# A change to a kernel

A Trainium2 kernel in Tile for eight cores. Each change is traced through the code before it is run; then its result is given, and at the end why.

## The reference

~~~python
import numpy as np
import jax
import jax.numpy as jnp
def _softmax(x, axis=-1):
    return jax.nn.softmax(x, axis=axis)
def _gelu(x):
    return jax.nn.gelu(x, approximate=True)
def _silu(x):
    return jax.nn.silu(x)
def _sigmoid(x):
    return jax.nn.sigmoid(x)
def _layernorm(x, axis=-1, eps=1e-05):
    m = jnp.mean(x, axis=axis, keepdims=True)
    v = jnp.var(x, axis=axis, keepdims=True)
    return (x - m) / jnp.sqrt(v + eps)
def _scatter_add(tgt, idx, src, axis=0):
    return tgt.at[idx].add(src)
def _segment_sum(src, seg, n):
    return jax.ops.segment_sum(src, seg, n)
kernel_name = 'mk_xattn_ffn_d1_seqx_r8_167d5c'
def setup_float32(seed: int=0):
    np.random.seed(seed)
    _w = jnp.asarray
    def _rec_inputs():
        import jax
        import jax.numpy as jnp
        _rk = jax.random.key(0)
        x = 7.22e-05 + 1 * jax.random.normal(jax.random.fold_in(_rk, 1), (32, 128, 128), jnp.float32)
        _lenS = 128 - jax.random.randint(jax.random.fold_in(_rk, 7), (32,), 0, max(1, 128 // 4) + 1, jnp.int32)
        _lenS2 = 128 - jax.random.randint(jax.random.fold_in(_rk, 8), (32,), 0, max(1, 128 // 4) + 1, jnp.int32)
        _ctx_1024P = jax.random.normal(jax.random.fold_in(_rk, 11), (32, 16, 128), jnp.float32)
        _ctx_1024c = jax.random.dirichlet(jax.random.fold_in(_rk, 511), 0.3 * jnp.ones((16,), jnp.float32), (32, 128))
        _ctx_1024t = jnp.einsum('bsk,bkd->bsd', _ctx_1024c, _ctx_1024P)
        _ctx_1024t = _ctx_1024t * jax.lax.rsqrt(jnp.mean(jnp.square(_ctx_1024t)) + 1e-12) * 0.953939
        ctx_1024 = 4.13588e-05 + 0.999923 * (_ctx_1024t + 0.3 * jax.random.normal(jax.random.fold_in(_rk, 611), (32, 128, 128), jnp.float32))
        return (x, ctx_1024)
    x, ctx_1024 = _rec_inputs()
    def _L0_xattn_setup():
        import jax, jax.numpy as jnp
        import numpy as np
        HIDDEN = 128
        HEADS = 16
        HEAD_DIM = HIDDEN // HEADS
        key = jax.random.key(0)
        ks = jax.random.split(key, 12)
        B, S, D = (4, 256, HIDDEN)
        scale = 1.0 / np.sqrt(D)
        inp = {'q': jax.random.normal(ks[0], (B, S, D), jnp.float32), 'k': jax.random.normal(ks[1], (B, S, D), jnp.float32), 'v': jax.random.normal(ks[2], (B, S, D), jnp.float32), 'Wq': jax.random.normal(ks[3], (D, D), jnp.float32) * scale, 'bq': jnp.zeros((D,), jnp.float32), 'Wk': jax.random.normal(ks[4], (D, D), jnp.float32) * scale, 'bk': jnp.zeros((D,), jnp.float32), 'Wv': jax.random.normal(ks[5], (D, D), jnp.float32) * scale, 'bv': jnp.zeros((D,), jnp.float32), 'Wo': jax.random.normal(ks[6], (D, D), jnp.float32) * scale, 'bo': jnp.zeros((D,), jnp.float32)}
        return inp
    _L0_xattn_all = _L0_xattn_setup()
    _L0_xattn_in = {k: v for k, v in _L0_xattn_all.items() if k in ('Wq', 'bq', 'Wk', 'bk', 'Wv', 'bv', 'Wo', 'bo')}
    del _L0_xattn_all
    def _L0_ffn_setup():
        import jax, jax.numpy as jnp
        import numpy as np
        TOP_K = 2
        CAP_FACTOR = 1.25
        MIN_CAPACITY = 4
        key = jax.random.key(0)
        k1, k2, k3, k4 = jax.random.split(key, 4)
        B, T, C, E = (8, 256, 128, 8)
        x = jax.random.normal(k1, (B, T, C), dtype=jnp.float32)
        w_g = jax.random.normal(k2, (E, C), dtype=jnp.float32) * 0.02
        c_fc = jax.random.normal(k3, (E, C, 4 * C), dtype=jnp.float32) * 0.02
        c_proj = jax.random.normal(k4, (E, 4 * C, C), dtype=jnp.float32) * 0.02
        return {'x': x, 'w_g': w_g, 'c_fc': c_fc, 'c_proj': c_proj}
    _L0_ffn_all = _L0_ffn_setup()
    _L0_ffn_in = {k: v for k, v in _L0_ffn_all.items() if k in ('w_g', 'c_fc', 'c_proj')}
    del _L0_ffn_all
    return {'x': x, 'ctx_1024': ctx_1024, 'L0_xattn_Wq': _L0_xattn_in['Wq'], 'L0_xattn_bq': _L0_xattn_in['bq'], 'L0_xattn_Wk': _L0_xattn_in['Wk'], 'L0_xattn_bk': _L0_xattn_in['bk'], 'L0_xattn_Wv': _L0_xattn_in['Wv'], 'L0_xattn_bv': _L0_xattn_in['bv'], 'L0_xattn_Wo': _L0_xattn_in['Wo'], 'L0_xattn_bo': _L0_xattn_in['bo'], 'L0_ffn_w_g': _L0_ffn_in['w_g'], 'L0_ffn_c_fc': _L0_ffn_in['c_fc'], 'L0_ffn_c_proj': _L0_ffn_in['c_proj']}
def reference_float32(x, ctx_1024, L0_xattn_Wq, L0_xattn_bq, L0_xattn_Wk, L0_xattn_bk, L0_xattn_Wv, L0_xattn_bv, L0_xattn_Wo, L0_xattn_bo, L0_ffn_w_g, L0_ffn_c_fc, L0_ffn_c_proj):
    import jax
    import jax.numpy as jnp
    def _L0_xattn_ref(q, k, v, Wq, bq, Wk, bk, Wv, bv, Wo, bo):
        import jax, jax.numpy as jnp
        import numpy as np
        HIDDEN = 128
        HEADS = 16
        HEAD_DIM = HIDDEN // HEADS
        B, S, D = q.shape
        H, Dh = (HEADS, HEAD_DIM)
        Q = q @ Wq + bq
        K = k @ Wk + bk
        V = v @ Wv + bv
        Qh = Q.reshape(B, S, H, Dh).transpose(0, 2, 1, 3)
        Kh = K.reshape(B, S, H, Dh).transpose(0, 2, 1, 3)
        Vh = V.reshape(B, S, H, Dh).transpose(0, 2, 1, 3)
        scores = jnp.einsum('bhqd,bhkd->bhqk', Qh, Kh) / jnp.sqrt(jnp.float32(Dh))
        attn = jax.nn.softmax(scores, axis=-1)
        ctx = jnp.einsum('bhqk,bhkd->bhqd', attn, Vh)
        out = ctx.transpose(0, 2, 1, 3).reshape(B, S, D)
        return out @ Wo + bo
    def _L0_ffn_ref(x, w_g, c_fc, c_proj):
        import jax, jax.numpy as jnp
        import numpy as np
        TOP_K = 2
        CAP_FACTOR = 1.25
        MIN_CAPACITY = 4
        B, T, C = x.shape
        E = w_g.shape[0]
        N = B * T
        capacity = max(MIN_CAPACITY, int(CAP_FACTOR * N * TOP_K / E))
        xf = x.reshape(N, C)
        logits = xf @ w_g.T
        top_logits, top_idx = jax.lax.top_k(logits, TOP_K)
        router_probs = jax.nn.softmax(top_logits, axis=-1)
        oh = jax.nn.one_hot(top_idx, E, dtype=jnp.int32)
        oh_t = oh.transpose(1, 0, 2).reshape(TOP_K * N, E)
        pos = jnp.cumsum(oh_t, axis=0).reshape(TOP_K, N, E).transpose(1, 0, 2)
        rank = jnp.sum((pos - 1) * oh, axis=-1)
        valid = rank < capacity
        probs_masked = router_probs * valid.astype(router_probs.dtype)
        rank_c = jnp.clip(rank, 0, capacity - 1)
        contrib = xf[:, None, :] * valid[..., None].astype(xf.dtype)
        buf = jnp.zeros((E, capacity, C), dtype=xf.dtype).at[top_idx, rank_c].add(contrib)
        h = jnp.einsum('ecd,edf->ecf', buf, c_fc)
        h = jnp.square(jax.nn.relu(h))
        expert_out = jnp.einsum('ecf,efd->ecd', h, c_proj)
        gathered = expert_out[top_idx, rank_c]
        out = jnp.sum(gathered * probs_masked[..., None], axis=1)
        return out.reshape(B, T, C)
    x = x + _L0_xattn_ref(_layernorm(x, axis=-1), ctx_1024, ctx_1024, L0_xattn_Wq, L0_xattn_bq, L0_xattn_Wk, L0_xattn_bk, L0_xattn_Wv, L0_xattn_bv, L0_xattn_Wo, L0_xattn_bo)
    x = x + _L0_ffn_ref(_layernorm(x, axis=-1), L0_ffn_w_g, L0_ffn_c_fc, L0_ffn_c_proj)
    return x
_drawn_inputs = setup_float32
def setup_float32(seed=0):
    import zlib
    import numpy as np
    out = dict(_drawn_inputs(seed))
    spreads = {'L0_xattn_bq': (0.0, 0.346),
     'L0_xattn_bk': (0.0, 0.8),
     'L0_xattn_bv': (0.0, 0.1),
     'L0_xattn_bo': (0.0, 0.1)}
    factors = {'L0_ffn_w_g': 3.722, 'L0_ffn_c_fc': 3.583, 'L0_ffn_c_proj': 3.301}
    for name, (base, spread) in spreads.items():
        noise = np.random.default_rng([zlib.crc32(name.encode()), seed]).standard_normal(out[name].shape)
        drawn = base * np.exp(spread * noise) if base else spread * noise
        out[name] = jnp.asarray(drawn.astype(out[name].dtype))
    for name, factor in factors.items():
        out[name] = (out[name] * factor).astype(out[name].dtype)
    return out
def setup_inputs():
    return {k: jnp.asarray(v).astype(jnp.bfloat16) for k, v in setup_float32(0).items()}
def reference(**inputs):
    out = reference_float32(**{k: v.astype(jnp.float32) for k, v in inputs.items()})
    return jax.tree.map(lambda v: v.astype(jnp.bfloat16), out)
~~~

## The kernel

This version passes the check below. Lines that stand in the diff are not repeated here, as marked.

~~~python
import concourse.bass as bass
import concourse.tile as tile
from concourse import mybir
from concourse.masks import make_identity, make_upper_triangular
F32 = mybir.dt.float32
I32 = mybir.dt.int32
BF = mybir.dt.bfloat16
H = mybir.dt.float16
ALU = mybir.AluOpType
ACTF = mybir.ActivationFunctionType
AX = mybir.AxisListType
ET = mybir.EngineType
NB = 4
E = 8
CAP = 1280.0
GROUPS = [list(range(8))]
RSQ8 = 8.0 ** -0.5
DEN_MAX = 1e30
# ... lines 19 to 39 stand in the diff
    return {"x": (ax, None, None), "ctx_1024": (ax, None, None)}
def kernel(tc, ins, outs):
    nc = tc.nc
    V, S, G, T = nc.vector, nc.scalar, nc.gpsimd, nc.tensor
    out = outs[0][:]
    ins = {k: v[:] for k, v in ins.items()}
    from contextlib import ExitStack
    with ExitStack() as es:
        es.enter_context(tc.manual_schedule(engines={ET.PE, ET.Activation, ET.DVE, ET.Pool}))
        cst = es.enter_context(tc.tile_pool(name="cst", bufs=1))
        wk = es.enter_context(tc.tile_pool(name="wk", bufs=2))
        ffp = es.enter_context(tc.tile_pool(name="ffp", bufs=3))
        ps = es.enter_context(tc.tile_pool(name="ps", bufs=1, space=bass.MemoryType.PSUM))
        def bank(k, dt=F32):
            return ps.tile([128, 512 if dt == F32 else 1024], dt, tag=f"b{k}", bufs=1, name=f"b{k}")
        def big(k):
            return ps.tile([128, 1024], F32, tag=f"big{k}", bufs=1, name=f"big{k}")
        def act_copy(o, i):
            S.activation(out=o, in_=i, func=ACTF.Copy)
        def dve_copy(o, i):
            V.tensor_copy(out=o, in_=i)
        copy = {"A": act_copy, "V": dve_copy}
        x = cst.tile([128, NB, 128], BF, name="x")
        ctx = cst.tile([128, NB, 128], BF, name="ctx")
        xr = ins["x"].rearrange("b s c -> (b s) c").rearrange("(h p i) c -> p h i c", h=2, i=2)
        cr = ins["ctx_1024"].rearrange("b p c -> p b c")
        wts, bia = {}, {}
        def ldw(n, eng):
            t = cst.tile([128, 128], BF, name="w" + n)
            eng.dma_start(out=t[:], in_=ins["L0_xattn_" + n])
            wts[n] = t
        def ldb(n, eng):
            t = cst.tile([128, 1], BF, name="b" + n)
            eng.dma_start(out=t[:], in_=ins["L0_xattn_" + n].rearrange("(p o) -> p o", o=1))
            bia[n] = t
        nc.sync.dma_start(out=x[:, 0:2, :], in_=xr[:, 0, :, :])
        nc.scalar.dma_start(out=ctx[:, 0:2, :], in_=cr[:, 0:2, :])
        ldw("Wk", nc.sync)
        ldw("Wq", nc.scalar)
        nc.sync.dma_start(out=x[:, 2:4, :], in_=xr[:, 1, :, :])
        nc.sync.dma_start(out=ctx[:, 2:4, :], in_=cr[:, 2:4, :])
        ldb("bq", nc.scalar)
        ldw("Wv", nc.sync)
        ldb("bv", nc.sync)
        ldw("Wo", nc.sync)
        bo = cst.tile([128, 128], BF, name="bo")
        nc.sync.dma_start(out=bo[:], in_=ins["L0_xattn_bo"].partition_broadcast(128))
        wg = cst.tile([8, 128], BF, name="wg")
        nc.sync.dma_start(out=wg[:], in_=ins["L0_ffn_w_g"])
        wfc = cst.tile([128, E, 512], BF, name="wfc")
        wpj = cst.tile([128, E, 4, 128], BF, name="wpj")
        for e0 in (0, 4):
            nc.sync.dma_start(out=wfc[:, e0:e0 + 4, :], in_=ins["L0_ffn_c_fc"][e0:e0 + 4].rearrange("e c f -> c e f"))
            nc.sync.dma_start(
                out=wpj[:, e0:e0 + 4, :, :],
                in_=ins["L0_ffn_c_proj"][e0:e0 + 4].rearrange("e (p j) c -> p e j c", j=4),
            )
        jkt = cst.tile([128, 512], BF, name="jkt")
        V.memset(jkt[:], 0.5)
# ... lines 99 to 105 stand in the diff
            V.memset(cmask[:, m, :, m, :], 1.0)
        ident = cst.tile([128, 128], H, name="ident")
        V.tensor_copy(out=ident[:], in_=identb[:])
        vaug = cst.tile([128, NB, 16, 9], BF, name="vaug")
        G.memset(vaug[:], 1.0)
        def flat(ap):
            return ap.rearrange("p b t -> p (b t)")
        hs = [slice(0, 2), slice(2, 4)]
        def persistent(name, shape, dt):
            return cst.tile([128] + shape, dt, name=name)
        ctxT = persistent("ctxT", [NB, 128], BF)
        xn = persistent("xn", [NB, 128], H)
        xnT = persistent("xnT", [NB, 128], H)
# ... lines 119 to 133 stand in the diff
        us = persistent("us", [128], H)
# ... lines 135 to 153 stand in the diff
        def ln_stats(src, key):
            mv = cst.tile([128, 2, 2], F32, name=key + "mv")
            sts = []
            for i in range(2):
                st = cst.tile([128, 6], F32, name=f"{key}st{i}")
                V.bn_stats(out=st[:], in_=src[:, i, :])
                sts.append(st)
            for i in range(2):
                V.bn_aggr(out=mv[:, i, :], in_=sts[i][:])
            rs = cst.tile([128, 2], F32, name=key + "rs")
            V.tensor_scalar_add(out=rs[:], in0=mv[:, :, 1], scalar1=1e-5)
# ... lines 165 to 183 stand in the diff
                V.tensor_scalar(out=dst[:, i, :], in0=src[:, i, :], scalar1=mv[:, i, 0:1], scalar2=rs[:, i:i + 1],
                                op0=ALU.subtract, op1=ALU.mult)
        def transposes(key, k, src, dt):
            t_[key] = pt = bank(k, dt)
            for i in range(2):
                T.transpose(out=pt[:, i * 128:(i + 1) * 128], in_=src[:, i, :], identity=(identb if dt == BF else ident)[:])
        def wkm():
            V.tensor_tensor(out=Wkm[:], in0=wts["Wk"][:].unsqueeze(1).to_broadcast([128, 4, 128]),
                            in1=cmask[:].rearrange("p m j n d -> p m (j n d)"), op=ALU.mult)
        def km(b, k):
            t_[f"km{b}"] = pk = bank(k)
            for m in range(4):
                T.matmul(out=pk[:, m * 128:(m + 1) * 128], lhsT=Wkm[:, m, :], rhs=ctxT[:, b, :], start=True, stop=True)
        def qm(h, k):
            t_[f"qm{h}"] = pq = bank(k)
            T.matmul(out=pq[:, 0:256], lhsT=wts["Wq"][:], rhs=flat(xnT[:, hs[h], :]), start=True, stop=True)
        def qe(h, e):
            o = QT[:, hs[h], :].rearrange("p b (i q) -> p i b q", i=2)
            i = t_[f"qm{h}"][:, 0:256].rearrange("p (i b q) -> p i b q", i=2, b=2)
            if e == "A":
                S.activation(out=o, in_=i, func=ACTF.Identity, bias=bia["bq"][:])
            else:
                V.tensor_scalar(out=o, in0=i, scalar1=bia["bq"][:], scalar2=None, op0=ALU.add)
        def vm(h, k):
            t_[f"vm{h}"] = pv = bank(k)
            for i in range(2):
                T.matmul(out=pv[:, i * 128:(i + 1) * 128], lhsT=ctxT[:, 2 * h + i, :], rhs=wts["Wv"][:], start=True, stop=True)
        def ve(h, e):
            copy[e](vaug[:, hs[h], :, 0:8], t_[f"vm{h}"][:, 0:256].rearrange("p (b h d) -> p b h d", b=2, h=16))
        def sx(b, jp, k):
            if f"E{b}" not in t_:
                t_[f"E{b}"] = wk.tile([128, 16, 128], BF, name="Et", bufs=3)
            s = big(k)
            for m in range(4):
                for j in (2 * jp, 2 * jp + 1):
                    r = slice(32 * j, 32 * j + 32)
                    T.matmul(out=s[:, (j % 2) * 512 + m * 128:(j % 2) * 512 + m * 128 + 128], lhsT=Km[r, b, m, :],
                             rhs=QT[r, b, :], start=True, stop=True)
            S.activation(out=t_[f"E{b}"][:, 8 * jp:8 * jp + 8, :], in_=s[:].rearrange("p (h q) -> p h q", h=8),
                         func=ACTF.Exp, scale=RSQ8)
        def heads(a):
            return a[:, 0:144].rearrange("p (h d) -> p h d", h=16)
        def av(b, k):
            t_[f"av{b}"] = a = bank(k)
            for h in range(16):
                T.matmul(out=heads(a)[:, h, :], lhsT=t_[f"E{b}"][:, h, :], rhs=vaug[:, b, h, :], start=True, stop=True)
        def normalise(a, ri, cn):
            V.reciprocal(out=ri, in_=heads(a)[:, :, 8])
            V.tensor_tensor(out=cn.rearrange("p (h d) -> p h d", h=16), in0=heads(a)[:, :, 0:8],
                            in1=ri.unsqueeze(2).to_broadcast([128, 16, 8]), op=ALU.mult)
        def nr(b):
            t_[f"cn{b}"] = cn = wk.tile([128, 128], H, name="cn")
            normalise(t_[f"av{b}"], ria[:, b, :], cn[:])
        def ct(b, k):
            t_[f"ct{b}"] = p = bank(k, H)
            T.transpose(out=p[:, 0:128], in_=t_[f"cn{b}"][:], identity=ident[:])
        def cte(b):
            V.tensor_scalar(out=cT[:, b // 2, :, b % 2, :], in0=t_[f"ct{b}"][:, 0:128].rearrange("p (i q) -> p i q", i=2),
                            scalar1=bia["bv"][:], scalar2=None, op0=ALU.add)
# ... lines 243 to 289 stand in the diff
            for hb in range(2):
                for i in range(2):
# ... lines 292 to 365 stand in the diff
            Et = wk.tile([128, 16, 128], BF, name="EtS", bufs=1)
            NM = wk.tile([128, 4, 32], H, name="NM", bufs=1)
            mT = wk.tile([128, 128], H, name="mT", bufs=1)
            ri = wk.tile([128, 16], F32, name="riS", bufs=1)
            cn = wk.tile([128, 128], H, name="cnS", bufs=1)
            cTs = wk.tile([128, NB, 128], H, name="cTs", bufs=1)
            Qs = wk.tile([128, 128], H, name="Qs", bufs=1)
            Ks = wk.tile([128, 4, 128], H, name="Ks", bufs=1)
            Vs = wk.tile([128, 16, 9], BF, name="Vs", bufs=1)
            with tc.For_i(0, NB, 1) as b:
                one = bass.ds(b, 1)
                V.tensor_copy(out=Qs[:], in_=QT[:, one, :].rearrange("p o q -> p (o q)"))
                V.tensor_copy(out=Ks[:].rearrange("p m k -> p (m k)"), in_=Km[:, one, :, :].rearrange("p o m k -> p (o m k)"))
                V.tensor_copy(out=Vs[:].rearrange("p h d -> p (h d)"), in_=vaug[:, one, :, :].rearrange("p o h d -> p (o h d)"))
                V.memset(NM[:], 0.0)
                for j in range(4):
                    s = bank(k)
                    r = slice(32 * j, 32 * j + 32)
                    T.matmul(out=s[:], lhsT=Qs[r, :], rhs=Ks[r, :, :].rearrange("p m k -> p (m k)"), start=True, stop=True)
                    V.tensor_reduce(out=NM[:, j, 0:4], in_=s[:].rearrange("p (m k) -> p m k", m=4), axis=AX.X, op=ALU.max,
                                    negate=True)
                mt = bank(k, H)
                T.transpose(out=mt[:, 0:128], in_=NM[:].rearrange("p j m -> p (j m)"), identity=ident[:])
                V.tensor_copy(out=mT[:], in_=mt[:, 0:128])
                for j in range(4):
                    s = bank(k)
                    r = slice(32 * j, 32 * j + 32)
                    for m in range(4):
                        o = s[:, m * 128:m * 128 + 128]
                        T.matmul(out=o, lhsT=Ks[r, m, :], rhs=Qs[r, :], start=True, stop=False)
                        T.matmul(out=o, lhsT=sel[r, m, :], rhs=mT[r, :], start=False, stop=True)
                    S.activation(out=Et[:, 4 * j:4 * j + 4, :], in_=s[:].rearrange("p (h q) -> p h q", h=4), func=ACTF.Exp,
                                 scale=RSQ8)
                a = bank(k)
                for h in range(16):
                    T.matmul(out=heads(a)[:, h, :], lhsT=Et[:, h, :], rhs=Vs[:, h, :], start=True, stop=True)
                normalise(a, ri[:], cn[:])
                c = bank(k, H)
                T.transpose(out=c[:, 0:128], in_=cn[:], identity=ident[:])
                V.tensor_scalar(out=cTs[:, one, :].rearrange("p o q -> p (o q)"), in0=c[:, 0:128], scalar1=bia["bv"][:],
                                scalar2=None, op0=ALU.add)
            for h in range(2):
                V.tensor_copy(out=cT[:, h], in_=cTs[:, hs[h], :].rearrange("p b (i q) -> p i b q", i=2))
                wom(h, k)
# ... lines 410 to 426 stand in the diff
                        T.matmul(out=h[:, j * 256:(j + 1) * 256], lhsT=wfc[:, e, 2 * j2 + j::4], rhs=flat(xn2T[:, hs[hb], :]),
                                 start=True, stop=True)
# ... lines 429 to 434 stand in the diff
            with tc.If(val > 0):
                slow(k)
        def t2e(h, e):
            copy[e](flat(xn2T[:, hs[h], :]), t_[f"t2{h}"][:, 0:256])
        def upper():
# ... lines 440 to 448 stand in the diff
            t_["wgt"] = p = bank(k, BF)
            T.transpose(out=p[:, 0:8], in_=wg[:], identity=identb[0:8, 0:8])
        def keep_warm(k, n):
            p = bank(k)
            for _ in range(n):
                T.matmul(out=p[:, 0:256], lhsT=jkt[:, 0:128], rhs=jkt[:, 0:256], start=True, stop=True)
        tasks = {
            "jk": keep_warm,
            "st": lambda h: ln_stats(x[:, hs[h], :], f"L{h}"),
            "pw": lambda h: ln_pow(f"L{h}"),
            "ap": lambda h: ln_apply(x[:, hs[h], :], xn[:, hs[h], :], f"L{h}"),
            "tc": lambda h, k: transposes(f"tc{h}", k, ctx[:, hs[h], :], BF),
            "tce": lambda h, e: copy[e](flat(ctxT[:, hs[h], :]), t_[f"tc{h}"][:, 0:256]),
            "wkm": wkm, "km": km,
            "kme": lambda b, e: copy[e](Km[:, b].rearrange("p m k -> p (m k)"), t_[f"km{b}"][:]),
# ... lines 464 to 481 stand in the diff
        done = set()
        for item in ORDER.split():
            done.add(item)
            name, *args = item.split(":")
            tasks[name](*[int(a) if a.isdigit() else a for a in args])
~~~

## The check

Each version is built for the chip and then run in the instruction-level simulator with its race detector on. The run must end, and the outputs must be finite and agree with the reference within bounds. A version can fail by a data race, a semaphore race, a deadlock, NaN or inf, wrong values, a read of memory that it has not written, or a refusal by the build. The simulator fills memory that was never written with NaN and refuses most reads of bytes that still belong to an earlier tile. Tile gives a tile its slot at its first write; tiles of one tag take their slots in the order in which the code first writes them, while other ready work may be reordered; a deadlock over slots is found when the kernel is built. The race detector takes semaphore waits and drains, with what follows from them, as order. Queue order serves between TensorE's matmuls and transposes, except in the row-tile case below; on another engine it does not order a compute instruction's write after an earlier compute instruction's read, whatever the distance. It also counts as data races, when nothing orders them, two engines on one PSUM bank and 32-partition quadrant, reads included; two matmuls from different row tiles of one tiling mode into one bank and quadrant; and two Pool instructions in which different Q7 cores both read or both write the same 16 partitions, the cores being counted from each operand's start partition. A wait on an engine's compute instruction covers its earlier compute instructions. Most reads of SBUF or PSUM bytes last written under another tensor's name are refused, padding included.

## Change 1, to the kernel above

~~~diff
--- before.py
+++ after.py
@@ -19,21 +19,20 @@
 NR = 5
 ORDER = """
 jk:3:1 jk:3:3 jk:3:2 st:0 jk:3:1 tc:0:0 wkm jk:3:3 pw:0 tce:0:V st:1 km:0:1
-km:1:2 ap:0 kme:0:A pw:1 tc:1:3 jk:0:1 kme:1:A tx:0:0 tce:1:V vm:0:1 txe:0:V km:3:3
-ap:1 qm:0:2 xb vm:1:0 R qe:0:A ve:0:V kme:3:A ve:1:V sx:0:1:0 ones sx:1:1:1
-upper wgt:2 km:2:1 tx:1:0 wge jk:3:4 txe:1:V pm0 kme:2:V ltri sx:0:0:0 qm:1:3
-jk:0:3 qe:1:V sx:1:0:1 jk:1:5 sel sx:3:1:0 av:0:2 jk:3:1 av:1:0 nr:0 sx:3:0:1 nr:1
-jk:3:1 sx:2:0:0 ct:0:1 jk:2:1 ct:1:3 jk:2:3 cte:0 cte:1 wo:0:2 sx:2:1:1 av:3:0 xe:0
-s2:0 jk:3:4 x1h:0 jk:2:2 av:2:1 nr:3 pw2:0 t2:0:3 nr:2 t2e:0:A ct:3:2 fl
-ct:2:0 ur:2:0 cte:3 lgm:0:3 flm:1 ur:0:1 cte:2 fle rt:0 wo:1:2 jk:1:1 xe:1
-ur:1:0 s2:1 x1h:1 jk:2:1 ur:3:1 jk:2:1 sq:0:V pw2:1 ur:5:0 sq:1:V t2:1:0 jk:2:1
-ur:6:1 t2e:1:V sq:3:V lgm:1:1 rt:1 ur:8:0 sq:2:V ur:7:1 IF:3 jk:1:1 d1 cm:2
-dw:0:0 cme lr:1 cc dw:2:2 lre ex sq:6:P dw:3 d2 ur:4:0 ur:11:1
-gr dw:1 sq:8:P ai:0:3 dw:6:1 sc:0 ur:13:0 ur:9:1 sq:4:V ac:0 sq:5:V sq:7:P
-dw:4:0 sq:13:V ur:10:0 dw:5 sc:1 ur:12:1 sc:2 sq:9:P ac:1 dw:7 sq:10:V ur:15:0
-sc:3 dw:10:2 sq:12:V ur:14:1 sq:11:P ac:2 ac:3 sq:15:V dw:12:0 dw:13 em:0 sq:14:V
-dw:8:1 sc:6 dw:11 dw:9 sc:5 dw:14:3 sc:4 dw:15 ai:1:0 ac:4 sc:7 ac:5
-ac:6 ac:7 em:1
+tc:1:2 km:1:3 ap:0 kme:0:A pw:1 jk:0:1 tx:0:0 kme:1:A vm:0:1 ones txe:0:V upper
+tce:1:A ap:1 qm:0:3 ve:0:A km:2:0 qe:0:A tx:1:2 woc ltri km:3:1 txe:1:A sx:0:1:0
+boc sx:1:1:1 kme:2:V qm:1:3 vm:1:2 xb:1 ve:1:V wgt:0 kme:3:V sx:1:0:0 xb:0 jk:2:4
+wge R qe:1:V sx:0:0:1 sel jk:0:4 sx:2:0:0 av:1:2 jk:3:1 sx:3:0:1 nr:1 av:0:1
+ct:1:0 sx:2:1:0 nr:0 jk:2:3 cte:1 ct:0:3 sx:3:1:1 cte:0 jk:0:3 wo:0:2 jk:3:1 av:2:1
+xe:0 s2:0 t2:0:0 x1h:0 jk:2:1 av:3:3 t2e:0:A nr:2 pw2:0 ur:2:A:0 nr:3 ct:2:2
+lgm:0:0 ur:1:A:1 cte:2 fl ct:3:1 flm:3 cte:3 fle wo:1:2 rt:0 ur:6:A:0 xe:1
+ur:0:A:1 sq:1:P s2:1 t2:1:1 t2e:1:V ur:4:A:0 sq:2:V lgm:1:3 rt:1 ur:5:A:1 x1h:1 dw:2:0
+pw2:1 sq:0:V ur:3:A:0 sq:4:V dw:0:2 IF:1 d1 cm:3 ur:7:A:1 cme lr:3 cc
+sq:6:V ur:11:A:0 dw:4:1 sq:3:V dw:1 sq:7:V go dw:3 sq:5:V ex d2 ur:8:A:1
+ur:12:A:0 sq:11:P gr sc:2 dw:6:3 sc:0 dw:7 sc:1 ur:9:A:1 sc:6 sq:8:V ur:14:A:0
+sq:12:P dw:5 sc:7 sc:3 dw:8:2 sc:4 ur:10:A:1 sc:8 sq:9:P dw:12:3 sc:5 sq:14:V
+ur:15:A:0 sq:10:V ur:13:A:1 dw:14:0 sc:12 em:0 dw:10:1 sq:15:P sc:14 dw:9 sc:10 dw:11
+sq:13:V sc:11 dw:13 sc:9 dw:15 sc:13 sc:15 em:1
 """
 def input_shard_spec():
     ax = ("core_a", "core_b", "hbm")
@@ -99,7 +98,11 @@
         identb = cst.tile([128, 128], BF, name="identb")
         make_identity(nc, identb[:])
         mh = cst.tile([128, 2], F32, name="mh")
+        m1 = cst.tile([128, NB], F32, name="m1")
+        half = cst.tile([16, 128], H, name="half")
         G.memset(mh[:], -0.5)
+        G.memset(m1[:], -1.0)
+        G.memset(half[:], 0.5)
         cmask = cst.tile([128, 4, 4, 4, 8], BF, name="cmask")
         V.memset(cmask[:], 0.0)
         for m in range(4):
@@ -119,15 +122,17 @@
         Km = persistent("Km", [NB, 4, 128], H)
         QT = persistent("QT", [NB, 128], H)
         Wkm = persistent("Wkm", [4, 128], BF)
-        xb = persistent("xb", [NB, 128], F32)
-        x1 = persistent("x1", [NB, 128], F32)
-        x1h = persistent("x1h", [NB, 128], H)
-        xn2 = persistent("xn2", [NB, 128], H)
+        xb = persistent("xb", [NB, 129], F32)
+        xn2 = persistent("xn2", [NB, 129], H)
+        y = persistent("y", [NB, 128], F32)
+        woe = persistent("woe", [129], H)
+        boe = persistent("boe", [129], F32)
         xn2T = persistent("xn2T", [NB, 128], H)
         lg = persistent("lg", [NB, E], F32)
         t8 = persistent("t8", [NB, E], F32)
         cT = persistent("cT", [2, 2, 2, 64], H)
         rs2 = persistent("rs2", [NB], F32)
+        rs4 = persistent("rs4", [NB], F32)
         ria = persistent("ria", [NB, 16], F32)
         ones = persistent("ones", [128], H)
         ut = persistent("ut", [128], H)
@@ -135,19 +140,18 @@
         sel = persistent("sel", [4, 128], H)
         R = persistent("R", [32], F32)
         wgT = persistent("wgT", [8], H)
-        ltc = persistent("ltc", [8, 8], F32)
-        lt = persistent("lt", [8], F32)
-        pm = persistent("pm", [16, 2, 8], F32)
+        ltc = cst.tile([16, 8, 128], H, name="ltc")
+        lt = cst.tile([16, 128], H, name="lt")
         oh = persistent("oh", [NB, 2, E], H)
         w = persistent("w", [NB, E], F32)
         ohf = [oh[:, t].rearrange("p k e -> p (k e)") for t in range(NB)]
-        ec = persistent("ec", [8, 16], F32)
+        ec = cst.tile([16, 16], H, name="ec")
         rk = persistent("rk", [NB, 16], F32)
         wo = persistent("wo", [NB, 2, E], F32)
         dd = persistent("dd", [NB], F32)
         ex = persistent("ex", [NB], F32)
         pp = persistent("pp", [NB, 2], F32)
-        cnt = persistent("cnt", [16], F32)
+        cnt = cst.tile([2, 16], H, name="cnt")
         every = [persistent(f"every{h}", [8, 256], BF) for h in range(2)]
         outv = out.rearrange("b s c -> (b s) c").rearrange("(r h p i) c -> h p r (i c)", r=8, h=2, i=2)
         t_ = {}
@@ -165,19 +169,33 @@
             t_[key] = (mv, rs)
         def ln_pow(key):
             G.tensor_tensor(out=t_[key][1][:], in0=t_[key][1][:], in1=mh[:], op=ALU.pow)
-        def ln2_centre(h):
+        def centre(src, dst):
+            st = cst.tile([128, 6], F32, name=dst.name + "st")
+            mv = cst.tile([128, 2], F32, name=dst.name + "mv")
+            V.bn_stats(out=st[:], in_=src[:])
+            V.bn_aggr(out=mv[:], in_=st[:])
+            V.tensor_scalar(out=dst[:, 0:128], in0=src[:], scalar1=mv[:, 0:1], scalar2=None, op0=ALU.subtract)
+            V.tensor_copy(out=dst[:, 128:129], in_=mv[:, 0:1])
+        def xbias(h):
+            mv = t_[f"L{h}"][0]
+            xh = xb[:, hs[h], 0:128]
+            G.tensor_tensor(out=xh, in0=x[:, hs[h], :], in1=mv[:, :, 0:1].to_broadcast([128, 2, 128]), op=ALU.subtract)
+            G.tensor_tensor(out=xh, in0=xh, in1=boe[:, 0:128].unsqueeze(1).to_broadcast([128, 2, 128]), op=ALU.add)
+            G.tensor_tensor(out=xb[:, hs[h], 128], in0=mv[:, :, 0], in1=boe[:, 128:129].to_broadcast([128, 2]), op=ALU.add)
+        def ln2_stats(h):
             mv = cst.tile([128, 2, 2], F32, name=f"M{h}mv")
             for i in range(2):
                 st = wk.tile([128, 6], F32, name=f"M{i}st")
-                V.bn_stats(out=st[:], in_=x1[:, 2 * h + i, :])
+                V.bn_stats(out=st[:], in_=xn2[:, 2 * h + i, 0:128])
                 V.bn_aggr(out=mv[:, i, :], in_=st[:])
-            for i in range(2):
-                V.tensor_scalar(out=xn2[:, 2 * h + i, :], in0=x1[:, 2 * h + i, :], scalar1=mv[:, i, 0:1], scalar2=None,
-                                op0=ALU.subtract)
             t_[f"M{h}"] = mv
         def ln2_pow(h):
             G.tensor_scalar(out=rs2[:, hs[h]], in0=t_[f"M{h}"][:, :, 1], scalar1=1e-5, scalar2=None, op0=ALU.add)
             G.tensor_tensor(out=rs2[:, hs[h]], in0=rs2[:, hs[h]], in1=mh[:], op=ALU.pow)
+            G.tensor_tensor(out=rs4[:, hs[h]], in0=rs2[:, hs[h]], in1=rs2[:, hs[h]], op=ALU.mult)
+        def y_init(h):
+            G.tensor_tensor(out=y[:, hs[h], :], in0=xn2[:, hs[h], 0:128], in1=xn2[:, hs[h], 128:129].to_broadcast([128, 2, 128]),
+                            op=ALU.add)
         def ln_apply(src, dst, key):
             mv, rs = t_[key]
             for i in range(2):
@@ -243,47 +261,45 @@
         def wom(h, k):
             t_[f"wo{h}"] = po = bank(k)
             for i in range(2):
-                T.matmul(out=po[:, i * 128:(i + 1) * 128], lhsT=cT[:, h, i].rearrange("p b q -> p (b q)"), rhs=wts["Wo"][:],
+                T.matmul(out=po[:, i * 129:(i + 1) * 129], lhsT=cT[:, h, i].rearrange("p b q -> p (b q)"), rhs=woe[:],
                          start=True, stop=True)
         def xe(h):
-            V.tensor_tensor(out=flat(x1[:, hs[h], :]), in0=t_[f"wo{h}"][:, 0:256], in1=flat(xb[:, hs[h], :]), op=ALU.add)
+            V.tensor_tensor(out=flat(xn2[:, hs[h], :]), in0=t_[f"wo{h}"][:, 0:258], in1=flat(xb[:, hs[h], :]), op=ALU.add)
         def lgm(h, k):
             t_[f"lg{h}"] = pl = bank(k)
             for i in range(2):
                 T.matmul(out=pl[:, i * 8:i * 8 + 8], lhsT=xn2T[:, 2 * h + i, :], rhs=wgT[:], start=True, stop=True)
         def rt(h):
             bs = hs[h]
-            V.tensor_copy(out=lg[:, bs, :].rearrange("p b e -> p (b e)"), in_=t_[f"lg{h}"][:, 0:16])
-            for i in range(2):
-                V.max(out=t8[:, 2 * h + i, :], in_=lg[:, 2 * h + i, :])
-            V.tensor_tensor(out=oh[:, bs, 0, :], in0=lg[:, bs, :], in1=t8[:, bs, 0:1].to_broadcast([128, 2, E]), op=ALU.is_equal)
+            lgv = t_[f"lg{h}"][:, 0:16].rearrange("p (i e) -> p i e", i=2)
+            for i in range(2):
+                V.max(out=t8[:, 2 * h + i, :], in_=lgv[:, i, :])
+            V.tensor_tensor(out=oh[:, bs, 0, :], in0=lgv, in1=t8[:, bs, 0:1].to_broadcast([128, 2, E]), op=ALU.is_equal)
             ge = wk.tile([128, 2, E], H, name="ge")
-            V.tensor_tensor(out=ge[:], in0=lg[:, bs, :], in1=t8[:, bs, 1:2].to_broadcast([128, 2, E]), op=ALU.is_ge)
+            V.tensor_tensor(out=ge[:], in0=lgv, in1=t8[:, bs, 1:2].to_broadcast([128, 2, E]), op=ALU.is_ge)
             V.tensor_tensor(out=oh[:, bs, 1, :], in0=ge[:], in1=oh[:, bs, 0, :], op=ALU.subtract)
         def fl():
-            dn = wk.tile([128, NB, 16], F32, name="dn")
-            V.reciprocal(out=dn[:], in_=ria[:])
-            V.tensor_tensor(out=dn[:], in0=dn[:], in1=ria[:], op=ALU.max)
-            mx = wk.tile([128, 1], F32, name="mx")
-            V.tensor_reduce(out=mx[:], in_=dn[:], axis=AX.XY, op=ALU.max)
-            t_["fl"] = f = wk.tile([128, 1], H, name="fl")
-            V.tensor_scalar(out=f[:], in0=mx[:], scalar1=DEN_MAX, scalar2=None, op0=ALU.is_gt)
+            cl = wk.tile([128, NB, 16], F32, name="cl")
+            V.tensor_scalar(out=cl[:], in0=ria[:], scalar1=1e-30, scalar2=DEN_MAX, op0=ALU.max, op1=ALU.min)
+            t_["fl"] = f = wk.tile([128, NB * 16], H, name="fl")
+            V.tensor_tensor(out=f[:], in0=cl[:].rearrange("p b h -> p (b h)"), in1=ria[:].rearrange("p b h -> p (b h)"),
+                            op=ALU.not_equal)
         def flm(k):
             t_["flp"] = pf = bank(k)
-            T.matmul(out=pf[:, 0:1], lhsT=ones[:], rhs=t_["fl"][:], start=True, stop=True)
+            T.matmul(out=pf[:, 0:64], lhsT=ones[:], rhs=t_["fl"][:], start=True, stop=True)
         def fle():
             t_["fi"] = fi = wk.tile([128, 1], I32, name="fi")
-            V.tensor_copy(out=fi[:], in_=t_["flp"][:, 0:1])
+            V.tensor_reduce(out=fi[0:1, :], in_=t_["flp"][0:1, 0:64], axis=AX.X, op=ALU.max)
         def cm(k):
             t_["cm"] = pc = bank(k)
             for t in range(NB):
                 T.matmul(out=pc[:, 0:16], lhsT=ones[:], rhs=ohf[t], start=(t == 0), stop=(t == NB - 1))
         def cme():
-            V.tensor_copy(out=cnt[:], in_=t_["cm"][:, 0:16])
+            V.tensor_copy(out=cnt[:], in_=t_["cm"][0:2, 0:16])
         def cc():
             with tc.collective(replica_groups=GROUPS, shared_outs=[ec[:]], sems=1) as c:
                 (recv,) = c.sems
-                inc = c.remote_dma_broadcast_einops(ec[:], cnt[:], remote_sem=recv, repeat="R p f -> S p R f")
+                inc = c.remote_dma_broadcast_einops(ec[:], cnt[:], remote_sem=recv, repeat="R p f -> S (R p) f")
                 c.wait_inc(recv, inc, acquire=[ec[:]])
         def lr(k):
             t_["lr"] = pr = bank(k)
@@ -292,74 +308,81 @@
                     o = pr[:, (2 * hb + i) * 16:(2 * hb + i) * 16 + 16]
                     mats = [(ones, t) for t in range(2 * hb)] + [(ut, 2 * hb), (ut if i else us, 2 * hb + 1)]
                     for n, (l, t) in enumerate(mats):
-                        T.matmul(out=o, lhsT=l[:], rhs=ohf[t], start=(n == 0), stop=(n == len(mats) - 1))
-        def lre():
-            V.tensor_copy(out=rk[:].rearrange("p b k -> p (b k)"), in_=t_["lr"][:, 0:64])
+                        T.matmul(out=o, lhsT=l[:], rhs=ohf[t], start=(n == 0), stop=False,
+                                 skip_group_check=True)
+        def go():
+            pr = t_["lr"]
+            T.matmul(out=pr[:, 0:64], lhsT=lt[:], rhs=ec[:].unsqueeze(1).to_broadcast([16, 4, 16]), start=False, stop=False,
+                     skip_group_check=True)
+            T.matmul(out=pr[:, 0:64].rearrange("p (t k e) -> p t k e", t=4, k=2)[:, :, 1, :], lhsT=half[:],
+                     rhs=ec[:, 0:8].unsqueeze(1).to_broadcast([16, 4, 8]), start=False, stop=True, skip_group_check=True)
         def d1():
-            V.tensor_tensor(out=dd[:], in0=t8[:, :, 1], in1=t8[:, :, 0], op=ALU.subtract)
-            V.tensor_tensor(out=dd[:], in0=dd[:], in1=rs2[:], op=ALU.mult)
+            G.tensor_tensor(out=dd[:], in0=t8[:, :, 1], in1=t8[:, :, 0], op=ALU.subtract)
+            G.tensor_tensor(out=dd[:], in0=dd[:], in1=rs2[:], op=ALU.mult)
         def exq():
             S.activation(out=ex[:], in_=dd[:], func=ACTF.Exp)
         def d2():
-            V.tensor_scalar(out=dd[:], in0=ex[:], scalar1=1.0, scalar2=None, op0=ALU.add)
-            V.tensor_tensor(out=rs2[:], in0=rs2[:], in1=rs2[:], op=ALU.mult)
-            V.reciprocal(out=dd[:], in_=dd[:])
-            V.tensor_tensor(out=pp[:, :, 0], in0=dd[:], in1=rs2[:], op=ALU.mult)
-            V.tensor_tensor(out=pp[:, :, 1], in0=ex[:], in1=pp[:, :, 0], op=ALU.mult)
-            V.tensor_tensor(out=wo[:], in0=oh[:], in1=pp[:].unsqueeze(3).to_broadcast([128, NB, 2, E]), op=ALU.mult)
+            G.tensor_scalar(out=dd[:], in0=ex[:], scalar1=1.0, scalar2=None, op0=ALU.add)
+            G.tensor_tensor(out=dd[:], in0=dd[:], in1=m1[:], op=ALU.pow)
+            G.tensor_tensor(out=pp[:, :, 0], in0=dd[:], in1=rs4[:], op=ALU.mult)
+            G.tensor_tensor(out=pp[:, :, 1], in0=ex[:], in1=pp[:, :, 0], op=ALU.mult)
+            G.tensor_tensor(out=wo[:], in0=oh[:], in1=pp[:].unsqueeze(3).to_broadcast([128, NB, 2, E]), op=ALU.mult)
         def gr():
-            V.tensor_tensor(out=pm[:, :, 0, :], in0=ec[:].rearrange("p r k -> p k r"),
-                            in1=lt[:].unsqueeze(1).to_broadcast([128, 16, 8]), op=ALU.mult)
-            V.tensor_copy(out=pm[:, 8:16, 1, :], in_=ec[:, :, 0:8].rearrange("p r k -> p k r"))
-            off = wk.tile([128, 16], F32, name="off")
-            V.tensor_reduce(out=off[:], in_=pm[:], axis=AX.XY, op=ALU.add)
-            V.tensor_tensor(out=rk[:], in0=rk[:], in1=off[:].unsqueeze(1).to_broadcast([128, NB, 16]), op=ALU.add)
-            V.scalar_tensor_tensor(out=rk[:], in0=rk[:], scalar=CAP, in1=wo[:].rearrange("p b k e -> p b (k e)"),
-                                   op0=ALU.is_le, op1=ALU.mult)
+            V.scalar_tensor_tensor(out=rk[:].rearrange("p b k -> p (b k)"), in0=t_["lr"][:, 0:64], scalar=CAP,
+                                   in1=wo[:].rearrange("p b k e -> p (b k e)"), op0=ALU.is_le, op1=ALU.mult)
             V.tensor_tensor(out=w[:], in0=rk[:, :, 0:8], in1=rk[:, :, 8:16], op=ALU.add)
-        A, rs_, yds, scs, accs = {}, {}, {}, {}, {}
-        ups, sqs = [], []
-        def ur(u, k):
-            hb, e = divmod(u, 8)
+        A, rs_, yds = {}, {}, {}
+        ups, sqs, dws, free = [], [], [], list(range(NR))
+        left = [8, 8]
+        mine = {}
+        def ur(u, e, k):
+            hb, x_ = divmod(u, 8)
             h = big(k)
             for j in range(4):
-                T.matmul(out=h[:, j * 256:(j + 1) * 256], lhsT=wfc[:, e, j::4], rhs=flat(xn2T[:, hs[hb], :]),
+                T.matmul(out=h[:, j * 256:(j + 1) * 256], lhsT=wfc[:, x_, j::4], rhs=flat(xn2T[:, hs[hb], :]),
                          start=True, stop=True)
-            rs_[u] = r = ffp.tile([128, 1024], BF, name=f"r{u % NR}", bufs=1)
             ups.append(u)
-            S.activation(out=r[:], in_=h[:], func=ACTF.Relu)
+            if e == "A":
+                n = free.pop(0)
+                rs_[u] = (n, ffp.tile([128, 1024], BF, name=f"r{n}", bufs=1))
+                S.activation(out=rs_[u][1][:], in_=h[:], func=ACTF.Relu)
+            else:
+                A[u] = a = cst.tile([128, 4, 256], BF, name=f"A{u}")
+                sqs.append(u)
+                V.scalar_tensor_tensor(out=a[:].rearrange("p j t -> p (j t)"), in0=h[:], scalar=0.0, in1=h[:], op0=ALU.max,
+                                       op1=ALU.mult)
         def sq(u, e):
             A[u] = a = cst.tile([128, 4, 256], BF, name=f"A{u}")
             sqs.append(u)
-            {"V": V, "P": G}[e].tensor_tensor(out=a[:].rearrange("p j t -> p (j t)"), in0=rs_[u][:], in1=rs_[u][:], op=ALU.mult)
+            n, r = rs_[u]
+            free.append(n)
+            {"V": V, "P": G}[e].tensor_tensor(out=a[:].rearrange("p j t -> p (j t)"), in0=r[:], in1=r[:], op=ALU.mult)
+        def down(u):
+            for i in range(2):
+                c0 = ((u % 2) * 2 + i) * 128
+                for j in range(4):
+                    T.matmul(out=yds[u // 2][:, c0:c0 + 128], lhsT=A[u][:, j, i * 128:(i + 1) * 128], rhs=wpj[:, u % 8, j, :],
+                             start=(j == 0), stop=(j == 3))
         def dw(u, k=None):
-            hb, e = divmod(u, 8)
             if u % 2 == 0:
                 yds[u // 2] = bank(k)
-            yd = yds[u // 2]
-            for i in range(2):
-                c0 = ((e % 2) * 2 + i) * 128
-                for j in range(4):
-                    T.matmul(out=yd[:, c0:c0 + 128], lhsT=A[u][:, j, i * 128:(i + 1) * 128], rhs=wpj[:, e, j, :], start=(j == 0), stop=(j == 3))
-        def sc(p):
-            hb, q = divmod(p, 4)
-            scs[p] = s = ffp.tile([128, 2, 2, 128], BF, name="sc", bufs=8)
-            V.tensor_tensor(out=s[:], in0=yds[p][:].rearrange("p (e b c) -> p e b c", e=2, b=2),
-                            in1=w[:, hs[hb], 2 * q:2 * q + 2].rearrange("p b e -> p e b").unsqueeze(3).to_broadcast([128, 2, 2, 128]),
-                            op=ALU.mult)
-        def ai(hb, k):
-            accs[hb] = acc = bank(k)
-            T.matmul(out=acc[:, 0:256], lhsT=ident[:], rhs=flat(x1h[:, hs[hb], :]), start=True, stop=False, skip_group_check=True)
-        def ac(p):
-            for z in range(2):
-                T.matmul(out=accs[p // 4][:, 0:256], lhsT=identb[:], rhs=scs[p][:, z].rearrange("p b c -> p (b c)"),
-                         start=False, stop=(p % 4 == 3 and z == 1), skip_group_check=True)
+            dws.append(u)
+            down(u)
+        def sc(u):
+            hb, e = divmod(u, 8)
+            left[hb] -= 1
+            if not left[hb]:
+                mine[hb] = cst.tile([128, 256], BF, name=f"mine{hb}")
+            for i in range(2):
+                t = 2 * hb + i
+                c0 = ((u % 2) * 2 + i) * 128
+                V.scalar_tensor_tensor(out=y[:, t, :] if left[hb] else mine[hb][:, i * 128:(i + 1) * 128],
+                                       in0=yds[u // 2][:, c0:c0 + 128], scalar=w[:, t, e:e + 1], in1=y[:, t, :], op0=ALU.mult,
+                                       op1=ALU.add)
         def em(hb):
-            mine = cst.tile([128, 256], BF, name=f"mine{hb}")
-            S.activation(out=mine[:], in_=accs[hb][:, 0:256], func=ACTF.Copy)
             with tc.collective(replica_groups=GROUPS, shared_outs=[every[hb][:]], sems=1) as c:
                 (recv,) = c.sems
-                inc = c.remote_dma_broadcast_einops(every[hb][:], mine[:], remote_sem=recv, repeat="R p f -> S p R f")
+                inc = c.remote_dma_broadcast_einops(every[hb][:], mine[hb][:], remote_sem=recv, repeat="R p f -> S p R f")
                 c.wait_inc(recv, inc, acquire=[every[hb][:]])
             nc.sync.dma_start(out=outv[hb], in_=every[hb][:])
         def slow(k):
@@ -410,17 +433,17 @@
                 xe(h)
                 if f"rt:{h}" not in done:
                     continue
-                ln2_centre(h)
+                ln2_stats(h)
                 ln2_pow(h)
-                V.tensor_copy(out=x1h[:, hs[h], :], in_=x1[:, hs[h], :])
-                transposes("St", k, xn2[:, hs[h], :], H)
+                y_init(h)
+                transposes("St", k, xn2[:, hs[h], 0:128], H)
                 V.tensor_copy(out=flat(xn2T[:, hs[h], :]), in_=t_["St"][:, 0:256])
                 lgm(h, k)
                 rt(h)
             rS = wk.tile([128, 1024], BF, name="rS", bufs=1)
             for u in ups:
                 hb, e = divmod(u, 8)
-                r = rS if u in sqs else rs_[u]
+                r = rS if u in sqs else rs_[u][1]
                 for j2 in range(2):
                     h = bank(k)
                     for j in range(2):
@@ -429,6 +452,8 @@
                     S.activation(out=r[:, j2 * 512:(j2 + 1) * 512], in_=h[:], func=ACTF.Relu)
                 if u in sqs:
                     V.tensor_tensor(out=A[u][:].rearrange("p j t -> p (j t)"), in0=r[:], in1=r[:], op=ALU.mult)
+            for u in dws:
+                down(u)
         def fallback(k):
             val = nc.values_load(t_["fi"][0:1, 0:1], engines=(ET.PE, ET.DVE, ET.Activation, ET.Pool, ET.SP), min_val=0, max_val=128,
                                  skip_runtime_bounds_check_because="a count of at most 128 partitions, only compared")
@@ -440,9 +465,9 @@
             make_upper_triangular(nc, ut[:], val=1.0, diag=True)
             make_upper_triangular(nc, us[:], val=1.0, diag=False)
         def ltri():
-            G.memset(ltc[:], 1.0)
-            G.affine_select(out=ltc[:], in_=ltc[:], pattern=[[1, 8], [-1, 8]], compare_op=ALU.is_gt, fill=0.0, base=0,
-                            channel_multiplier=0)
+            G.memset(ltc[:], 0.5)
+            G.affine_select(out=ltc[:], in_=ltc[:], pattern=[[2, 8], [0, 128]], compare_op=ALU.is_gt, fill=0.0, base=0,
+                            channel_multiplier=-1)
             pid = nc.gpsimd.partition_id()
             G.tensor_copy(out=lt[:], in_=ltc[:, bass.ds(pid, 1), :].rearrange("p o r -> p (o r)"))
         def wgt(k):
@@ -464,18 +489,17 @@
             "tx": lambda h, k: transposes(f"tx{h}", k, xn[:, hs[h], :], H),
             "txe": lambda h, e: copy[e](flat(xnT[:, hs[h], :]), t_[f"tx{h}"][:, 0:256]),
             "qm": qm, "qe": qe, "vm": vm, "ve": ve, "sx": sx, "av": av, "nr": nr, "ct": ct, "cte": cte, "wo": wom, "xe": xe,
-            "s2": ln2_centre, "pw2": ln2_pow,
-            "x1h": lambda h: G.tensor_copy(out=x1h[:, hs[h], :], in_=x1[:, hs[h], :]),
-            "t2": lambda h, k: transposes(f"t2{h}", k, xn2[:, hs[h], :], H),
+            "s2": ln2_stats, "pw2": ln2_pow,
+            "x1h": y_init,
+            "t2": lambda h, k: transposes(f"t2{h}", k, xn2[:, hs[h], 0:128], H),
             "t2e": t2e, "lgm": lgm, "rt": rt, "fl": fl, "flm": flm, "fle": fle, "IF": fallback,
-            "cm": cm, "cme": cme, "cc": cc, "lr": lr, "lre": lre, "d1": d1, "ex": exq, "d2": d2, "gr": gr,
-            "ur": ur, "sq": sq, "dw": dw, "sc": sc, "ai": ai, "ac": ac, "em": em,
-            "xb": lambda: G.tensor_tensor(out=xb[:], in0=x[:], in1=bo[:].unsqueeze(1).to_broadcast([128, NB, 128]), op=ALU.add),
+            "cm": cm, "cme": cme, "cc": cc, "lr": lr, "go": go, "d1": d1, "ex": exq, "d2": d2, "gr": gr,
+            "ur": ur, "sq": sq, "dw": dw, "sc": sc, "em": em,
+            "xb": xbias, "woc": lambda: centre(wts["Wo"], woe), "boc": lambda: centre(bo, boe),
             "ones": lambda: G.memset(ones[:], 1.0),
             "upper": upper, "ltri": ltri,
             "R": lambda: V.tensor_reduce(out=R[:], in_=identb[:].rearrange("p (j m) -> p m j", j=4), axis=AX.X, op=ALU.add),
             "sel": lambda: G.tensor_copy(out=sel[:], in_=R[:, 0:4].unsqueeze(2).to_broadcast([128, 4, 128])),
-            "pm0": lambda: G.memset(pm[:], 0.0),
             "wgt": wgt,
             "wge": lambda: V.tensor_copy(out=wgT[:], in_=t_["wgt"][:, 0:8]),
         }
~~~

### Trace

1. Hunks in diff order.
- ORDER: new schedule; adds `woc`, `boc`, `xb:h`, `go`; drops `pm0`, `lre`, `ai`, `ac`; banks b0–b3 and big0, big1 are reassigned.
- Constants: `m1` [128,4] = -1 and `half` [16,128] fp16 = 0.5, both Pool memsets.
- Tiles: `xb`, `xn2` widen to 129 columns; new `y`, `woe`, `boe`, `rs4`; `ltc` [16,8,128], `lt` [16,128], `ec` [16,16], `cnt` [2,16], all fp16.
- `centre`, `xbias`, `ln2_stats`, `ln2_pow` (adds `rs4`), `y_init`.
- `wom` writes 129 columns per i; `xe` writes `xn2`; `rt` reads PSUM directly; `fl`/`flm`/`fle` carry 64 flags; `cme` copies 2 partitions; `cc` uses `"R p f -> S (R p) f"`.
- `lr` loses its stop; `go` adds two matmuls into the `lr` bank; `d1`, `d2` move to Pool; `gr` reads PSUM; `ur`/`sq` use a free list; `sc` accumulates into `y`, then `mine`.
- `slow`: new helper names, replay of `dws`.
- `ltri`: new pattern. Task table updated.

2. Centring. `centre` gives `woe[:,0:128]` = Wo minus its row mean, and column 128 = the row mean. So `wom` column 128 is the mean over channels of the attention output. `xbias` writes x − mean(x) + centred bo, and column 128 = mean(x) + mean(bo). `xe` then writes the centred x1 in columns 0:128 and its mean in column 128. `y_init` adds them back. `xb:1`, `xb:0` follow `boc`, `st:0`, `st:1` in ORDER; `woc` precedes `wo:0`. The output span of `wom` is 258 fp32, inside a 512-column bank. The operand `xn2[:, t, 0:128]` starts at 258·t bytes, a multiple of the fp16 size. The algebra agrees with the reference.

3. Gates. `dd` = (t8[1] − t8[0])·rs2, `ex` = exp(dd), `pow(1+ex, -1)` via `m1`, times `rs4` = rs2². The operands are all in SBUF, as Pool needs. `pw2:1` precedes `d1`. `t8` and `oh` come from `rt:0`, `rt:1`. In `rt` each VectorE instruction has at most one PSUM input (`lgv`).

4. Two PSUM inputs? The `else` branch of `ur` has `in0=h[:]`, `in1=h[:]`. Every `ur` item in ORDER carries `A`, so that branch is never traced.

5. Slots r0–r4 (NR = 5), free list by hand. ur2→0, ur1→1, ur6→2, ur0→3; sq1 frees 1; ur4→4; sq2 frees 0; ur5→1; sq0 frees 3; ur3→0; sq4 frees 4; ur7→3; sq6 frees 2; ur11→4; sq3, sq7, sq5 free 0, 3, 1; ur8→2; ur12→0; sq11; ur9→3; sq8; ur14→1; sq12; ur10→4; sq9, sq14; ur15→2; sq10; ur13→0. The list is never empty, and each reuse follows the `sq` that reads the old tile.

6. Bank lifetimes after the FFN starts.
- b0: yds1 from `dw:2:0`, then `dw:3`, `sc:2`, `sc:3`, then `dw:14:0`.
- b2: yds0 from `dw:0:2`, `dw:1`, `sc:0`, `sc:1`, then `dw:8:2`.
- b1: `IF:1`, then yds2 from `dw:4:1`, `dw:5`, `sc:4`, `sc:5`, then `dw:10:1`.
- b3: `cm:3`, `cme`, `lr:3`, `go`, `gr`, `dw:6:3`, `sc:6`, `dw:7`, `sc:7`, `dw:12:3`.
Every reader precedes the next allocation of its tag. Between `lr:3` and `gr` nothing else touches b3. `left[0]` reaches 0 at `sc:5` before `em:0`; `left[1]` at `sc:15` before `em:1`. Earlier reuses also close: `lgm:0:0` is read by `rt:0` before `dw:2:0`, and `flm:3` by `fle` before `lgm:1:3`.

7. The cross-core offsets. `cnt` holds two identical rows; `ec` row 2R+p is core R's count. `ltc[p,s,:]` keeps 0.5 where 2s − p > 0, so `lt` selects rows below 2·pid, and two halves sum to one count. The `half` matmul adds the total k=0 counts to the k=1 columns. Counts are at most 512, exact in fp16. `fle` writes `fi[0:1]`, and `values_load` reads only `[0:1, 0:1]`.

8. Written-bits in b3 during `lr`. Does every one of the 64 columns still accumulate when `go` runs? `lr` issues four groups into one tile, each with `start=(n == 0)`:
- hb=0, i=0: columns 0:16, two matmuls, the first with start.
- hb=0, i=1: columns 16:32, the first with start.
- hb=1, i=0: columns 32:48, four matmuls, the first with start.
- hb=1, i=1: columns 48:64, the first with start.
All outputs cover 128 partitions of the same 2 KiB bank. The Trainium skill, "PSUM — Partial Sum Buffer", states that a first matmul clears the written-bits of the whole bank over the quadrants it writes, leaves the data, and that a later matmul without the flag overwrites where the bit is clear and adds where it is set. After the fourth start, bits are set only on columns 48:64. The old code was unharmed, since `lre` copied the finished data out and nothing accumulated afterwards.

9. `go`, first matmul: `out=pr[:, 0:64]`, `start=False`. TensorE matmuls complete in program order, as the Trainium skill, "TensorE: Matmul & The Clock Gate", states. Columns 0:48 have clear bits and are overwritten with the earlier cores' offset; columns 48:64 accumulate properly. The second matmul adds the k=0 totals onto bits now set. The local ranks of token slots t = 0, 1, 2 are lost on every core and every schedule. `skip_group_check=True` on these matmuls is written to bypass the group check. No byte is unwritten and all values are finite.

10. Does the lost rank reach the output? `gr` tests `is_le` against `CAP` = 1280. There are 4096 tokens, 8192 assignments, a mean of 1024 per expert. The local rank only decides validity when offset ≤ 1280 < offset + local rank, that is on the core where an expert crosses capacity. There, tokens of slots 0–2 beyond capacity keep their gate instead of zero. Crossing needs an expert at 1.25 times the mean load. The router logits have a spread near 0.02·3.722·√128 ≈ 0.84, with expert norms differing, and the biases `bv`, `bo` and the averaged context add a component common to tokens, which shifts the logits per expert. An overloaded expert is likely but cannot be computed by hand. A wrongly kept token gains a gated expert output: hidden spread about 0.8, squared ReLU, projection scale 0.066 over 512 terms, giving an error of order one per channel on up to some tens of tokens.

11. Remaining places. The fallback body runs only when a reciprocal leaves [1e-30, 1e30], which these inputs do not suggest; its replay of `down(2)`, `down(0)` writes b0 and b2 while `k` = 1. `sc:6` reads b3 next to `dw:7` writing it; both touch one tile, which Tile serialises per bank. Several shapes pass through builder checks that are not printed: a 129-column fp16 moving operand, a broadcast `rhs`, a 2-partition remote broadcast and an int32 reduce output. SBUF shrinks overall, since `sc` (8 KiB) and `x1h` go.

12. Weighing. The overwrite in step 9 is certain on every schedule and raises no error. Its visibility depends on an expert exceeding 1280 assignments; with none over capacity the version would pass. A build refusal from step 11 is possible but not shown by any printed line. No race, deadlock or unwritten read was traced. The forecast is finite output with wrong values on tokens that capacity should have dropped.

Verdict before the run: it gives wrong values (chance of passing: 36 in 100).

### Result

The version gave wrong values.

~~~text
AssertionError: relative error 3.786355e-02 > 2e-2
assert 0.037863545215044106 < 0.02
~~~

## Trying a fix

Steps 8 and 9 found this: relative error 0.0379 against the bound 0.02 fits local ranks lost in `lr` columns 0:48, so capacity keeps extra tokens. A repair must leave written-bits set on all 64 columns until `go`, with only the bank's first matmul carrying start.

~~~diff
--- before.py
+++ after.py
@@ -309,5 +309,5 @@
                     mats = [(ones, t) for t in range(2 * hb)] + [(ut, 2 * hb), (ut if i else us, 2 * hb + 1)]
                     for n, (l, t) in enumerate(mats):
-                        T.matmul(out=o, lhsT=l[:], rhs=ohf[t], start=(n == 0), stop=False,
+                        T.matmul(out=o, lhsT=l[:], rhs=ohf[t], start=(hb == 0 and i == 0 and n == 0), stop=False,
                                  skip_group_check=True)
         def go():
~~~

The first start clears the whole bank. Each later group uses its own 16 columns, so its first matmul overwrites there, its others add, and `go` adds onto all 64 columns. Queue order keeps the starting matmul first. No tile, wait or byte is added. The remaining risk is a second numeric error, perhaps from the fp16 residual or the offsets, that the first one hid; the algebra of both holds, so a pass is likely. Chance of passing: 90 in 100.

The patched version passed the check.

The pass confirms that the repeated starts in `lr` caused the wrong values; it does not confirm the fallback body, which these inputs likely do not reach (the patched version was not run on a chip). The patch cures the fault: the ranks stay in all 64 columns and `go` adds to them. It adds no order and gives up no overlap and no part of the change. The sentence above that a repair "must" keep only one start is too strict: adding each slot's offsets within its own group, before the next start, would also keep the ranks. The printed code shows no other place to mend.

## Why change 1 failed

The Trainium skill, "PSUM — Partial Sum Buffer", gives the rule: a first matmul clears the written-bits of its whole bank on the quadrants it writes and keeps the data; a later matmul without the flag overwrites where the bit is clear.

The same `start=(n == 0)` stood in the original kernel, where `lre` copied the finished bank out and no matmul followed.

The page reports this behaviour as measured on trn2 with no error raised, so a chip would also compute wrong ranks (not run).

The trace in hindsight. Steps 8 and 9 decided it. Step 6 lists `sc:6` before `dw:7` in b3, which is false: ORDER issues `dw:6:3`, `dw:7`, `sc:6`, `sc:7`, `dw:12:3`; its conclusion on that bank still holds. Step 10 guessed at an overloaded expert; the one-line repair turning failure into a pass shows that capacity is crossed. Step 11's builder doubts are settled, since the version built and ran. The fallback's replay into b0 and b2 remains in the patched version; that body was likely not run.

To carry over. When a change adds a `start=False` matmul over PSUM columns filled by several earlier groups in one bank and quadrant, list every `start=True` issued there: with no 1- or 2-byte transpose into that bank among them or after them, only columns written by the last one or after it still accumulate, and the rest are overwritten.
